# A change to a kernel

A Trainium2 kernel in Tile for eight cores. Each change is traced through the code before it is run; then its result is given, and at the end why.

## The inputs

From the reference program:

~~~python
kernel_name = 'mk_pixart_seq_d1_seqx_r2_67aa4b'
~~~

The reference program's inputs, by name, type and shape, before any split over the cores:

~~~text
x: bfloat16 [16, 1024, 512]
ctx_1024: bfloat16 [16, 64, 512]
cond_1024: bfloat16 [16, 512]
L0_xcond_Wq: bfloat16 [512, 512]
L0_xcond_bq: bfloat16 [512]
L0_xcond_Wkv: bfloat16 [512, 1024]
L0_xcond_bkv: bfloat16 [1024]
L0_xcond_Wp: bfloat16 [512, 512]
L0_xcond_bp: bfloat16 [512]
L0_xcond_Wss_q: bfloat16 [512, 1024]
L0_xcond_bss_q: bfloat16 [1024]
L0_xcond_Wss_kv: bfloat16 [512, 1024]
L0_xcond_bss_kv: bfloat16 [1024]
~~~

## The kernel

This version passes the check below.

~~~python
from concourse import mybir, bass
from concourse.libnrt import PhysicalAddress, fabric_of
from concourse.kernels.custom_comms.mesh import tile_mesh_allgather_device
from concourse.masks import make_identity
BF = mybir.dt.bfloat16
F32 = mybir.dt.float32
ALL = ("core_a", "core_b", "hbm")
ACTF = mybir.ActivationFunctionType
ALU = mybir.AluOpType
ENG = mybir.EngineType
CHUNKS = [[(0, 0, 2)], [(0, 2, 4)], [(0, 6, 2), (1, 0, 2)], [(1, 2, 4)], [(1, 6, 2)]]
NF = [sum(n for _, _, n in ch) for ch in CHUNKS]
NCH = len(CHUNKS)
SAFE = 1e30
def input_shard_spec():
    return {"x": (ALL, None, None), "ctx_1024": (ALL, None, None),
            "L0_xcond_Wss_q": (None, ALL), "L0_xcond_Wss_kv": (None, ALL),
            "L0_xcond_bss_q": (ALL,), "L0_xcond_bss_kv": (ALL,)}
def address(arm, rank):
    lg = arm.logical - arm.logical % 8 + rank
    for pnc in range(8):
        pa = PhysicalAddress(node_id=arm.pa.node_id, rid=arm.pa.rid, pnc=pnc)
        if pa.to_logical() == lg:
            return pa
    raise AssertionError("no such rank")
def engines(src, dst):
    return fabric_of("TRN2").reachable_engines(src.rid, src.pnc // 2, dst.rid, dst.pnc // 2)
GRAINS = [(0, 0, 1), (0, 1, 1)] + [(c, f, 2) for c in range(1, NCH - 1) for f in (0, 2)] + [(NCH - 1, 0, 1), (NCH - 1, 1, 1)]
def place(c, f):
    for b, f0, n in CHUNKS[c]:
        if f < n:
            return b, f0 + f
        f -= n
ORDER = [
    "S1 V0 X T0 T1 T2 T3 A0 Q0 A1 q1 n P0 Q2 P1 q3 x N0 V1",
    "S1 T0 T1 T2 T3 S2 A0 n S3 Q0 A1 A2 q1 A3 q2 Q3 N0 P0 P1 x",
    "S1 T0 T1 T2 T3 S2 A0 p2 n S3 Q0 A1 p3 A2 q1 A3 q2 Q3 N0 P0 P1 x",
    "S1 T0 T1 T2 T3 S2 A0 p2 S3 Q0 A1 p3 A2 q1 A3 q2 Q3 N0 P0 P1",
    "S1 p2 A0 A1 p3 w12 P0 P1",
]
def dview(t, b, f, n):
    return t[b, :, :].rearrange("(p f) d -> p f d", p=128)[:, f:f + n]
def kernel(tc, ins, outs):
    nc = tc.nc
    out = outs[0]
    x, ctx, cond = ins["x"], ins["ctx_1024"], ins["cond_1024"]
    W = {k[9:]: v for k, v in ins.items() if k.startswith("L0_xcond_")}
    SC = 1.0 / (32.0 ** 0.5)
    RG = [list(range(8))]
    with tc.sbuf_pool(name="const", bufs=1) as cp, \
         tc.sbuf_pool(name="work", bufs=2) as wk, \
         tc.sbuf_pool(name="small", bufs=2) as sm, \
         tc.psum_pool(name="ps_mm", bufs=2) as pmm, \
         tc.psum_pool(name="ps_s", bufs=1) as pss, \
         tc.psum_pool(name="ps_o", bufs=2) as pso:
        land = [cp.tile([128, 7, n, 512], BF, name=f"land{i}") for i, (c, f, n) in enumerate(GRAINS)]
        xt = [cp.tile([128, NF[c], 512], BF, name=f"x{c}") for c in range(NCH)]
        wq = cp.tile([128, 4, 512], BF, name="wq")
        wk_ = cp.tile([128, 4, 512], BF, name="wk_")
        wv = cp.tile([128, 4, 512], BF, name="wv")
        wp = cp.tile([128, 4, 512], BF, name="wp")
        kT = cp.tile([128, 4, 2, 64], BF, name="kT")
        vd = [cp.tile([128, 512], BF, name=f"v{b}") for b in range(2)]
        ident = cp.tile([128, 128], BF, name="ident")
        ones = cp.tile([128, 32], BF, name="ones")
        bcol = cp.tile([128, 8], F32, name="bcol")
        bpb = cp.tile([128, 512], BF, name="bpb")
        bvb = cp.tile([128, 512], BF, name="bvb")
        eps = cp.tile([128, 1], F32, name="eps")
        cs = cp.tile([16, 512], BF, name="cs")
        wss = [cp.tile([128, 4, 128], BF, name=f"wss{i}") for i in range(2)]
        bss = cp.tile([128, 2], BF, name="bss")
        brow = cp.tile([8, 128], BF, name="brow")
        cx = cp.tile([128, 512], BF, name="cx")
        mine = cp.tile([128, 2, 16], F32, name="mine")
        every = cp.tile([128, 8, 2, 16], F32, name="every")
        ss = cp.tile([128, 8, 2, 2], F32, name="ss")
        sums = cp.tile([128, NCH, 2, 4], F32, name="sums")
        okay = cp.tile([128, 8], BF, name="okay")
        okays = cp.tile([128, 8, 8], BF, name="okays")
        def load_x(c, lo, n):
            return nc.sync.dma_start(out=xt[c][:, lo:lo + n], in_=dview(x, *place(c, lo), n))
        pid = nc.vector.partition_id()
        table = nc.scalar.preload_act_table_set("natural_log_exp_and_others")
        nc.sync.dma_start(out=cs[:], in_=cond[:, :])
        for i, n in enumerate(("Wss_kv", "Wss_q")):
            nc.sync.dma_start(out=wss[i][:], in_=W[n][:, :].rearrange("(p k) n -> p k n", k=4))
        load_x(0, 0, 2)
        nc.sync.dma_start(out=cx[:], in_=ctx[:, :, :].rearrange("b k d -> (b k) d"))
        with tc.issue_after(table.ins):
            nc.scalar.dma_start(out=bss[:, 0:1], in_=W["bss_kv"][:].rearrange("(p o) -> p o", o=1))
            nc.scalar.dma_start(out=bss[:, 1:2], in_=W["bss_q"][:].rearrange("(p o) -> p o", o=1))
            nc.scalar.dma_start(out=brow[0:4], in_=W["bq"][:].rearrange("(r p) -> r p", p=128))
            nc.scalar.dma_start(out=brow[4:8], in_=W["bkv"][0:512].rearrange("(r p) -> r p", p=128))
        make_identity(nc, ident[:])
        nc.vector.memset(ones[:], 1.0)
        nc.vector.memset(eps[:], 1e-5)
        nc.gpsimd.memset(sums[:], 0.0)
        def rstd(o, v):
            nc.scalar.activation(o, v, ACTF.Ln, bias=eps[:])
            nc.scalar.activation(o, o, ACTF.Exp, scale=-0.5)
        def warm(n):
            t = pso.tile([128, 512], F32, name="warm", tag="oz")
            for i in range(n):
                nc.tensor.matmul(t[:, 0:128], ident[:], ident[:], start=True, stop=True)
        def softmax_is_safe(cc):
            good = sm.tile([128, NCH * 8], F32, name="good", bufs=1)
            count = sm.tile([128, 1], F32, name="count", bufs=1)
            nc.vector.tensor_scalar(good[:], sums[:].rearrange("p c i u -> p (c i u)"), SAFE, 0.0, ALU.is_le, ALU.add, accum_out=count[:])
            nc.vector.tensor_copy(okay[:], count[:].broadcast_to([128, 8]))
            cc.remote_dma_broadcast_einops(okays[:], okay[:], remote_sem=cc.sems[len(GRAINS)], repeat="R p f -> S p R f",
                                           local_sem=cc.sems[len(GRAINS) + 1])
            cc.wait_inc(cc.sems[len(GRAINS)], 16, acquire=[okays[:]])
            cc.wait_inc(cc.sems[len(GRAINS) + 1], nc.gpsimd.remote_dma_broadcast_local_sem_inc, acquire_for_writing=[okay[:]],
                        block_collective=True)
        def all_safe():
            tot = pso.tile([128, 8], F32, name="tot", tag="oz")
            nc.tensor.matmul(tot[0:32], ones[:], okays[:, :, 0], start=True, stop=True)
            one = sm.tile([1, 1], F32, name="one", bufs=1)
            nc.vector.tensor_reduce(one[:], tot[0:1], mybir.AxisListType.X, ALU.add)
            flag = sm.tile([1, 1], mybir.dt.int32, name="flag", bufs=1)
            nc.vector.tensor_copy(flag[:], one[:])
            return nc.values_load(flag[0:1, 0:1])
        def with_true_max():
            half = nc.dram_tensor("redone", [2, 1024, 512], BF)
            full = nc.dram_tensor("redone_all", [16, 1024, 512], BF)
            for c in range(NCH):
                xf = xt[c]
                for f in range(0, NF[c], 2):
                    load_x(c, f, 2)
                n = Norm(c)
                n.stats(*range(NF[c]))
                n.rstd(0, NF[c])
                n.apply(*range(NF[c]))
                xT = wk.tile([128, 4, 512], BF, name="xT", bufs=1)
                qT = wk.tile([128, 4, 512], BF, name="qT")
                onT = wk.tile([128, 4, 512], BF, name="onT")
                transposes(c, n.xn, xT, 0, 1, 2, 3)
                for g in range(4):
                    qproj(c, xT, qT, g)
                for f in range(NF[c]):
                    b = place(c, f)[0]
                    rows = slice(f * 128, f * 128 + 128)
                    o = pso.tile([128, 2, 512], F32, name="o", tag="oz")
                    for jp in range(2):
                        S = pss.tile([128, 2, 512], F32, name="Sq", tag="S")
                        for g in range(4):
                            for ji in range(2):
                                j = 2 * jp + ji
                                nc.tensor.matmul(S[:, ji, g * 64:g * 64 + 64], qT[32 * j:32 * j + 32, g, rows], kT[32 * j:32 * j + 32, g, b],
                                                 start=True, stop=True, tile_position=(32 * j, 0))
                        Sv = S[:, :, 0:256].rearrange("p a (g k) -> p a g k", k=64)
                        m = sm.tile([128, 2, 4], F32, name="m", bufs=1)
                        z = sm.tile([128, 2, 4], F32, name="z", bufs=1)
                        e = sm.tile([128, 2, 4, 64], F32, name="e", bufs=1)
                        p = sm.tile([128, 2, 4, 64], BF, name="p", bufs=1)
                        pT = sm.tile([128, 2, 2, 128], BF, name="pT", bufs=1)
                        nc.vector.tensor_reduce(m[:], Sv, mybir.AxisListType.X, ALU.max)
                        for a in range(2):
                            nc.vector.tensor_tensor(e[:, a], Sv[:, a], m[:, a].unsqueeze(2).broadcast_to([128, 4, 64]), ALU.subtract)
                        nc.scalar.activation(e[:], e[:], ACTF.Exp, scale=SC)
                        nc.vector.tensor_reduce(z[:], e[:], mybir.AxisListType.X, ALU.add)
                        nc.vector.reciprocal(z[:], z[:])
                        for a in range(2):
                            nc.vector.tensor_tensor(p[:, a], e[:, a], z[:, a].unsqueeze(2).broadcast_to([128, 4, 64]), ALU.mult)
                        tp = pmm.tile([128, 2, 2, 128], BF, name="pt", tag="mm")
                        for ji in range(2):
                            for gp in range(2):
                                nc.tensor.transpose(tp[:, ji, gp], p[:, ji, 2 * gp:2 * gp + 2].rearrange("p a k -> p (a k)"), ident[:])
                        nc.vector.tensor_copy(pT[:], tp[:])
                        for ji in range(2):
                            j = 2 * jp + ji
                            for gp in range(2):
                                for gi in range(2):
                                    hd = (2 * gp + gi) * 4 + j
                                    nc.tensor.matmul(o[32 * j:32 * j + 32, gi, gp * 128:gp * 128 + 128],
                                                     vd[b][64 * gi:64 * gi + 64, hd * 32:hd * 32 + 32], pT[64 * gi:64 * gi + 64, ji, gp],
                                                     start=True, stop=True, tile_position=(64 * gi, 32 * j))
                    for gi in range(2):
                        nc.vector.tensor_copy(onT[:].rearrange("p (gp gi) n -> p gi gp n", gi=2)[:, gi, :, rows],
                                              o[:, gi, 0:256].rearrange("p (gp n) -> p gp n", gp=2))
                project(c, onT, *range(NF[c]))
                for f in range(0, NF[c], 2):
                    nc.sync.dma_start(out=dview(half, *place(c, f), 2), in_=xf[:, f:f + 2])
            tile_mesh_allgather_device(tc, full[:, :, :], half[:, :, :], replica_groups=RG)
            nc.sync.dma_start(out=out[:, :, :], in_=full[:, :, :])
        class Norm:
            def __init__(self, c):
                self.c = c
                self.st = sm.tile([128, 4, 6], F32, name="lst")
                self.mv = sm.tile([128, 4, 2], F32, name="lmv")
                self.rs = sm.tile([128, 4], F32, name="lrs")
                self.xn = wk.tile([128, 4, 512], BF, name="xn")
            def stats(self, *fs):
                for f in fs:
                    nc.vector.bn_stats(self.st[:, f], xt[self.c][:, f])
                for f in fs:
                    nc.vector.bn_aggr(self.mv[:, f], self.st[:, f])
            def rstd(self, lo, hi):
                rstd(self.rs[:, lo:hi], self.mv[:, lo:hi, 1])
            def apply(self, *fs):
                for f in fs:
                    nc.vector.tensor_scalar(self.xn[:, f], xt[self.c][:, f], self.mv[:, f, 0:1], self.rs[:, f:f + 1], ALU.subtract, ALU.mult)
                    nc.gpsimd.tensor_tensor(xt[self.c][:, f], xt[self.c][:, f], bpb[:], ALU.add)
        def transposes(c, xn, xT, *ks, act=()):
            for k in ks:
                tp = pmm.tile([128, 512], BF, name="tp", tag="mm")
                for f in range(NF[c]):
                    nc.tensor.transpose(tp[:, f * 128:(f + 1) * 128], xn[:, f, k * 128:(k + 1) * 128], ident[:])
                at = 0
                for b, _, n in CHUNKS[c]:
                    o, i = xT[:, k, at:at + n * 128], tp[:, at:at + n * 128]
                    s, t = ss[:, k, 1, b:b + 1], ss[:, 4 + k, 1, b:b + 1]
                    at += n * 128
                    if k in act:
                        nc.scalar.activation(o, i, ACTF.Identity, bias=t, scale=s)
                    else:
                        nc.vector.tensor_scalar(o, i, s, t, ALU.mult, ALU.add)
        def qproj(c, xT, qT, g, dve=False):
            n = NF[c] * 128
            pq = pmm.tile([128, 512], F32, name="pq", tag="mm")
            for k in range(4):
                nc.tensor.matmul(pq[:, 0:n], wq[:, k, g * 128:(g + 1) * 128], xT[:, k, 0:n], start=(k == 0), stop=(k == 3))
            if dve:
                return nc.vector.tensor_scalar(qT[:, g, 0:n], pq[:, 0:n], bcol[:, g:g + 1], None, ALU.add)
            else:
                return nc.scalar.activation(qT[:, g, 0:n], pq[:, 0:n], ACTF.Identity, bias=bcol[:, g:g + 1])
        def scores(c, qT, E, u):
            w = NF[c] * 64
            ng, jp = 512 // w, u % 2
            S = pss.tile([128, 2, 512], F32, name="S")
            for gi in range(ng):
                g = u // 2 * ng + gi
                for h in range(2):
                    b = place(c, h * NF[c] // 2)[0]
                    for j in (2 * jp, 2 * jp + 1):
                        nc.tensor.matmul(S[64 * h:64 * h + 64, j % 2, gi * w:gi * w + w], kT[32 * j:32 * j + 32, g, b],
                                         qT[32 * j:32 * j + 32, g, w * h:w * h + w],
                                         start=True, stop=True, tile_position=(32 * j, 64 * h))
            E[u] = wk.tile([128, 2, 512], BF, name=f"E{u}", bufs=1)
            nc.scalar.activation(E[u][:].rearrange("p a n -> p (a n)"), S[:].rearrange("p a n -> p (a n)"), ACTF.Exp, scale=SC,
                                 accum_out=sums[:, c, 0, u:u + 1])
        def attend(c, E, onT, a):
            w = NF[c] * 64
            ng, ns = 256 // w, 512 // w
            oz = pso.tile([128, 2, 512], F32, name="oz")
            for z in (1, 0):
                for gi in range(ng):
                    g = a * ng + gi
                    for j in range(4):
                        for h in range(2):
                            b = place(c, h * NF[c] // 2)[0]
                            hd = g * 4 + j
                            lhs = ones[64 * h:64 * h + 64, :] if z else vd[b][64 * h:64 * h + 64, hd * 32:hd * 32 + 32]
                            nc.tensor.matmul(oz[32 * j:32 * j + 32, h, z * 256 + gi * w:z * 256 + gi * w + w], lhs,
                                             E[2 * (g // ns) + j // 2][64 * h:64 * h + 64, j % 2, g % ns * w:g % ns * w + w],
                                             start=True, stop=True, tile_position=(64 * h, 32 * j))
            rz = sm.tile([128, 2, 256], F32, name="rz")
            nc.scalar.activation(rz[:], oz[:, :, 256:512], ACTF.Ln)
            nc.scalar.activation(rz[:], rz[:], ACTF.Exp, scale=-1.0, accum_out=sums[:, c, 1, a:a + 1])
            split = "p h (g n) -> p h g n"
            return nc.vector.tensor_tensor(onT[:, a * ng:a * ng + ng, 0:2 * w].rearrange("p g (h n) -> p h g n", h=2),
                                           oz[:, :, 0:256].rearrange(split, g=ng), rz[:].rearrange(split, g=ng), ALU.mult)
        def project(c, onT, *fs):
            for f in fs:
                po = pmm.tile([128, 512], F32, name="po", tag="mm")
                for g in range(4):
                    nc.tensor.matmul(po[:], onT[:, g, f * 128:(f + 1) * 128], wp[:, g], start=(g == 0), stop=(g == 3))
                nc.vector.tensor_tensor(xt[c][:, f], po[:], xt[c][:, f], ALU.add)
        def send(cc, i):
            c, lo, n = GRAINS[i]
            b, f = place(c, lo)
            for arm in tc.SwitchCoreId([ENG.Pool, ENG.SP], n=128):
                r = arm.logical % 8
                own = xt[c][:, lo:lo + n]
                if r == 0:
                    if i == 0:
                        cc.wait_entry_barrier(synchronizes=[l[:] for l in land])
                    nc.sync.dma_start(out=dview(out, b, f, n), in_=own)
                    cnt = sum(engines(address(arm, s), arm.pa).bit_count() for s in range(1, 8))
                    cc.wait_inc(cc.sems[i], cnt, acquire=[land[i][:]])
                    for s in range(1, 8):
                        nc.sync.dma_start(out=dview(out, 2 * s + b, f, n), in_=land[i][:, s - 1])
                else:
                    pa = address(arm, 0)
                    cc.remote_dma(land[i][:, r - 1], own, remote_sem=cc.sems[i], pid=pa.pnc, routing_id=pa.rid,
                                  dma_engine_mask=engines(arm.pa, pa))
        with tc.manual_schedule(engines={ENG.PE, ENG.Activation, ENG.DVE}):
            n0 = Norm(0)
            with tc.collective(replica_groups=RG, shared_outs=[every[:]], sems=2) as cc:
                recv, sent = cc.sems
                tcn = pmm.tile([128, 4, 16], BF, name="tcn", tag="mm")
                for k in range(4):
                    nc.tensor.transpose(tcn[:, k], cs[:].rearrange("b (p k) -> b k p", k=4)[:, k], ident[0:16, 0:16])
                sg = sm.tile([128, 4, 16], F32, name="sg", bufs=1)
                sil = sm.tile([128, 4, 16], BF, name="sil", bufs=1)
                nc.scalar.activation(sg[:], tcn[:], ACTF.Exp, scale=-1.0)
                nc.scalar.activation(sg[:], sg[:], ACTF.Ln, bias=1.0)
                nc.scalar.activation(sg[:], sg[:], ACTF.Exp, scale=-1.0)
                nc.vector.tensor_tensor(sil[:], tcn[:], sg[:], ALU.mult)
                pst = pmm.tile([128, 2, 16], F32, name="pst", tag="mm")
                for i in range(2):
                    for k in range(4):
                        nc.tensor.matmul(pst[:, i], wss[i][:, k], sil[:, k], start=(k == 0), stop=(k == 3))
                done = nc.vector.tensor_tensor(mine[:], pst[:], bss[:].unsqueeze(2).broadcast_to([128, 2, 16]), ALU.add)
                cc.remote_dma_broadcast_einops(every[:].rearrange("p r i b -> p r (i b)"), mine[:].rearrange("p i b -> p (i b)"),
                                               remote_sem=recv, repeat="R p f -> S p R f", local_sem=sent)
                cc.wait_inc(recv, 16, acquire=[every[:]])
                cc.wait_inc(sent, nc.gpsimd.remote_dma_broadcast_local_sem_inc, acquire_for_writing=[mine[:]], block_collective=True)
                first = nc.sync.dma_start(out=wq[:], in_=W["Wq"][:, :].rearrange("(k p) n -> p k n", p=128))
                tc.add_manual_dep(first.ins, done.ins.name, mybir.DependencyInfo(mybir.DependencyClass.Sync, mybir.DependencyReason.DATA),
                                  reason="loads behind the exchange")
                with tc.issue_after(first.ins):
                    nc.sync.dma_start(out=wk_[:], in_=W["Wkv"][:, 0:512].rearrange("(k p) n -> p k n", p=128))
                    nc.sync.dma_start(out=wv[:], in_=W["Wkv"][:, 512:1024].rearrange("(k p) n -> p k n", p=128))
                    load_x(1, 0, 2)
                    load_x(1, 2, 2)
                    nc.sync.dma_start(out=bvb[:], in_=W["bkv"][512:1024].partition_broadcast(128))
                    nc.sync.dma_start(out=wp[:], in_=W["Wp"][:, :].rearrange("(k p) n -> p k n", p=128))
                    nc.sync.dma_start(out=bpb[:], in_=W["bp"][:].partition_broadcast(128))
                    for c in range(2, NCH):
                        for f in range(0, NF[c], 2):
                            load_x(c, f, 2)
            st = sm.tile([128, 6], F32, name="st", bufs=1)
            mv = sm.tile([128, 2], F32, name="mv", bufs=1)
            rs = sm.tile([128, 1], F32, name="rs", bufs=1)
            nm = sm.tile([128, 1], F32, name="nm", bufs=1)
            cn = sm.tile([128, 512], BF, name="cn", bufs=1)
            n0.stats(0, 1)
            n0.rstd(0, 2)
            warm(25)
            nc.vector.bn_stats(st[:], cx[:])
            nc.vector.bn_aggr(mv[:], st[:])
            rstd(rs[:], mv[:, 1:2])
            nc.vector.tensor_copy(ss[:], every[:, :, :, bass.ds(pid * 2, 2)])
            nc.vector.tensor_scalar(ss[:, 0:4], ss[:, 0:4], 1.0, None, ALU.add)
            skv, tkv = sm.tile([128, 8], F32, name="skv", bufs=1), sm.tile([128, 8], F32, name="tkv", bufs=1)
            nc.vector.tensor_copy(skv[:].rearrange("p (k b) -> p k b", b=2), ss[:, 0:4, 0])
            nc.vector.tensor_copy(tkv[:].rearrange("p (k b) -> p k b", b=2), ss[:, 4:8, 0])
            nc.vector.scalar_tensor_tensor(nm[:], mv[:, 0:1], -1.0, rs[:], ALU.mult, ALU.mult)
            nc.scalar.activation(cn[:], cx[:], ACTF.Identity, bias=nm[:], scale=rs[:])
            tcx = pss.tile([128, 4, 2, 64], BF, name="tcx", tag="S")
            for k in range(4):
                nc.tensor.transpose(tcx[:, k].rearrange("p b n -> p (b n)"), cn[:, k * 128:(k + 1) * 128], ident[:])
            n0.apply(0, 1)
            tb = pmm.tile([128, 8], BF, name="tb", tag="mm")
            nc.tensor.transpose(tb[:], brow[:], ident[0:8, 0:8])
            warm(12)
            xkf = sm.tile([128, 8, 64], F32, name="xkf", bufs=1)
            xkT = sm.tile([128, 4, 2, 64], BF, name="xkT", bufs=1)
            flat = "p k b n -> p (k b) n"
            nc.vector.tensor_copy(bcol[:], tb[:])
            nc.vector.tensor_tensor(xkf[:], tcx[:].rearrange(flat), skv[:].unsqueeze(2).broadcast_to([128, 8, 64]), ALU.mult)
            xT = wk.tile([128, 4, 512], BF, name="xT", bufs=1)
            transposes(0, n0.xn, xT, 0, 1, act=(0, 2))
            nc.vector.tensor_tensor(xkT[:].rearrange(flat), xkf[:], tkv[:].unsqueeze(2).broadcast_to([128, 8, 64]), ALU.add)
            transposes(0, n0.xn, xT, 2, 3, act=(0, 2))
            pk = pso.tile([128, 4, 2, 64], F32, name="pk", tag="oz")
            for g in range(4):
                for k in range(4):
                    nc.tensor.matmul(pk[:, g], wk_[:, k, g * 128:(g + 1) * 128], xkT[:, k], start=(k == 0), stop=(k == 3))
            qT = wk.tile([128, 4, 512], BF, name="qT")
            nc.vector.tensor_tensor(kT[:].rearrange("p g b n -> p g (b n)"), pk[:].rearrange("p g b n -> p g (b n)"),
                                    bcol[:, 4:8].unsqueeze(2).broadcast_to([128, 4, 128]), ALU.add)
            for g in range(3):
                qproj(0, xT, qT, g, dve=g == 1)
            last = qproj(0, xT, qT, 3, dve=True)
            E = {}
        with tc.manual_schedule(engines={ENG.PE}):
            scores(0, qT, E, 0)
            def values(b):
                pv = pso.tile([128, 512], F32, name="pv", tag="oz")
                for k in range(4):
                    for t in range(2):
                        nc.tensor.matmul(pv[64 * t:64 * t + 64], xkT[:, k, b], wv[:, k], start=(k == 0), stop=(k == 3),
                                         tile_position=(0, 64 * t))
                nc.vector.tensor_tensor(vd[b][:], pv[:], bvb[:], ALU.add)
            n = Norm(1)
            with tc.issue_after(last.ins):
                n.stats(0, 1, 2, 3)
            n.rstd(0, 4)
            norms = {1: n}
            with tc.collective(replica_groups=RG, shared_outs=[l[:] for l in land] + [okays[:]], sems=len(GRAINS) + 2) as cc:
                left = {i: n for i, (c, lo, n) in enumerate(GRAINS)}
                prev = None
                def proj(c, onT, f):
                    project(c, onT, f)
                    for i, (gc, lo, n) in enumerate(GRAINS):
                        if gc == c and lo <= f < lo + n:
                            left[i] -= 1
                            if not left[i]:
                                send(cc, i)
                for c in range(NCH):
                    onT = wk.tile([128, 4, 512], BF, name="onT")
                    if c + 1 < NCH:
                        nx = norms[c + 1]
                        xT = wk.tile([128, 4, 512], BF, name="xT", bufs=1)
                        qN = wk.tile([128, 4, 512], BF, name="qT")
                    for op in ORDER[c].split():
                        op, i = op[0], int(op[1:] or 0)
                        if op == "S":
                            scores(c, qT, E, i)
                        elif op == "A":
                            m = attend(c, E, onT, i)
                            if c == NCH - 1 and i == 1:
                                softmax_is_safe(cc)
                        elif op == "P":
                            proj(c, onT, i)
                        elif op == "p":
                            proj(c - 1, prev, i)
                        elif op == "T":
                            transposes(c + 1, nx.xn, xT, i)
                        elif op in "Qq":
                            qproj(c + 1, xT, qN, i, dve=op == "q")
                        elif op == "N":
                            scores(c + 1, qN, E, i)
                        elif op == "V":
                            values(i)
                        elif op == "X":
                            nx.apply(*range(NF[c + 1]))
                        elif op == "n":
                            norms[c + 2] = n = Norm(c + 2)
                            with tc.issue_after(m.ins):
                                n.stats(*range(NF[c + 2]))
                            n.rstd(0, NF[c + 2])
                        elif op == "x":
                            n.apply(*range(NF[c + 2]))
                        elif op == "w":
                            warm(i)
                    prev, qT = onT, qN
        safe = all_safe()
        with tc.If(safe != 8 * 128 * NCH * 8):
            with_true_max()
~~~

## The check

Each version is built for the chip and then run in the instruction-level simulator with its race detector on. The run must end, and the outputs must be finite and agree with the reference within bounds. A version can fail by a data race, a semaphore race, a deadlock, NaN or inf, wrong values, a read of memory that it has not written, or a refusal by the build. The simulator fills memory that was never written with NaN and refuses most reads of bytes that still belong to an earlier tile. Tile gives a tile its slot at its first write; tiles of one tag take their slots in the order in which the code first writes them, while other ready work may be reordered; a deadlock over slots is found when the kernel is built.

## Change 1, to the kernel above

~~~diff
--- before.py
+++ after.py
@@ -32,7 +32,7 @@
             return b, f0 + f
         f -= n
 ORDER = [
-    "S1 V0 X T0 T1 T2 T3 A0 Q0 A1 q1 n P0 Q2 P1 q3 x N0 V1",
+    "S1 V0 A0 A1 X T0 T1 T2 T3 Q0 P0 P1 n q1 Q2 q3 N0 V1 x",
     "S1 T0 T1 T2 T3 S2 A0 n S3 Q0 A1 A2 q1 A3 q2 Q3 N0 P0 P1 x",
     "S1 T0 T1 T2 T3 S2 A0 p2 n S3 Q0 A1 p3 A2 q1 A3 q2 Q3 N0 P0 P1 x",
     "S1 T0 T1 T2 T3 S2 A0 p2 S3 Q0 A1 p3 A2 q1 A3 q2 Q3 N0 P0 P1",
@@ -87,6 +87,7 @@
             nc.sync.dma_start(out=wss[i][:], in_=W[n][:, :].rearrange("(p k) n -> p k n", k=4))
         load_x(0, 0, 2)
         nc.sync.dma_start(out=cx[:], in_=ctx[:, :, :].rearrange("b k d -> (b k) d"))
+        nc.sync.dma_start(out=wq[:], in_=W["Wq"][:, :].rearrange("(k p) n -> p k n", p=128))
         with tc.issue_after(table.ins):
             nc.scalar.dma_start(out=bss[:, 0:1], in_=W["bss_kv"][:].rearrange("(p o) -> p o", o=1))
             nc.scalar.dma_start(out=bss[:, 1:2], in_=W["bss_q"][:].rearrange("(p o) -> p o", o=1))
@@ -303,15 +304,39 @@
                     for k in range(4):
                         nc.tensor.matmul(pst[:, i], wss[i][:, k], sil[:, k], start=(k == 0), stop=(k == 3))
                 done = nc.vector.tensor_tensor(mine[:], pst[:], bss[:].unsqueeze(2).broadcast_to([128, 2, 16]), ALU.add)
+                st = sm.tile([128, 6], F32, name="st", bufs=1)
+                mv = sm.tile([128, 2], F32, name="mv", bufs=1)
+                rs = sm.tile([128, 1], F32, name="rs", bufs=1)
+                nm = sm.tile([128, 1], F32, name="nm", bufs=1)
+                cn = sm.tile([128, 512], BF, name="cn", bufs=1)
+                tb = pso.tile([128, 8], BF, name="tb", tag="oz")
+                nc.tensor.transpose(tb[:], brow[:], ident[0:8, 0:8])
+                warm(28)
+                n0.stats(0, 1)
+                n0.rstd(0, 2)
+                nc.vector.bn_stats(st[:], cx[:])
+                nc.vector.bn_aggr(mv[:], st[:])
+                rstd(rs[:], mv[:, 1:2])
+                n0.apply(0, 1)
+                nc.vector.scalar_tensor_tensor(nm[:], mv[:, 0:1], -1.0, rs[:], ALU.mult, ALU.mult)
+                nc.vector.tensor_copy(bcol[:], tb[:])
+                nc.scalar.activation(cn[:], cx[:], ACTF.Identity, bias=nm[:], scale=rs[:])
+                tps = [pmm.tile([128, 2, 256], BF, name=f"tp{i}", tag="mm") for i in range(2)]
+                for k in range(4):
+                    for f in range(2):
+                        nc.tensor.transpose(tps[k // 2][:, k % 2, f * 128:(f + 1) * 128], n0.xn[:, f, k * 128:(k + 1) * 128], ident[:])
+                tcx = pss.tile([128, 4, 2, 64], BF, name="tcx", tag="S")
+                for k in range(4):
+                    nc.tensor.transpose(tcx[:, k].rearrange("p b n -> p (b n)"), cn[:, k * 128:(k + 1) * 128], ident[:])
                 cc.remote_dma_broadcast_einops(every[:].rearrange("p r i b -> p r (i b)"), mine[:].rearrange("p i b -> p (i b)"),
                                                remote_sem=recv, repeat="R p f -> S p R f", local_sem=sent)
                 cc.wait_inc(recv, 16, acquire=[every[:]])
                 cc.wait_inc(sent, nc.gpsimd.remote_dma_broadcast_local_sem_inc, acquire_for_writing=[mine[:]], block_collective=True)
-                first = nc.sync.dma_start(out=wq[:], in_=W["Wq"][:, :].rearrange("(k p) n -> p k n", p=128))
-                tc.add_manual_dep(first.ins, done.ins.name, mybir.DependencyInfo(mybir.DependencyClass.Sync, mybir.DependencyReason.DATA),
+                arrived = nc.vector.tensor_copy(ss[:], every[:, :, :, bass.ds(pid * 2, 2)])
+                first = nc.sync.dma_start(out=wk_[:], in_=W["Wkv"][:, 0:512].rearrange("(k p) n -> p k n", p=128))
+                tc.add_manual_dep(first.ins, arrived.ins.name, mybir.DependencyInfo(mybir.DependencyClass.Sync, mybir.DependencyReason.DATA),
                                   reason="loads behind the exchange")
                 with tc.issue_after(first.ins):
-                    nc.sync.dma_start(out=wk_[:], in_=W["Wkv"][:, 0:512].rearrange("(k p) n -> p k n", p=128))
                     nc.sync.dma_start(out=wv[:], in_=W["Wkv"][:, 512:1024].rearrange("(k p) n -> p k n", p=128))
                     load_x(1, 0, 2)
                     load_x(1, 2, 2)
@@ -321,49 +346,28 @@
                     for c in range(2, NCH):
                         for f in range(0, NF[c], 2):
                             load_x(c, f, 2)
-            st = sm.tile([128, 6], F32, name="st", bufs=1)
-            mv = sm.tile([128, 2], F32, name="mv", bufs=1)
-            rs = sm.tile([128, 1], F32, name="rs", bufs=1)
-            nm = sm.tile([128, 1], F32, name="nm", bufs=1)
-            cn = sm.tile([128, 512], BF, name="cn", bufs=1)
-            n0.stats(0, 1)
-            n0.rstd(0, 2)
-            warm(25)
-            nc.vector.bn_stats(st[:], cx[:])
-            nc.vector.bn_aggr(mv[:], st[:])
-            rstd(rs[:], mv[:, 1:2])
-            nc.vector.tensor_copy(ss[:], every[:, :, :, bass.ds(pid * 2, 2)])
             nc.vector.tensor_scalar(ss[:, 0:4], ss[:, 0:4], 1.0, None, ALU.add)
-            skv, tkv = sm.tile([128, 8], F32, name="skv", bufs=1), sm.tile([128, 8], F32, name="tkv", bufs=1)
-            nc.vector.tensor_copy(skv[:].rearrange("p (k b) -> p k b", b=2), ss[:, 0:4, 0])
-            nc.vector.tensor_copy(tkv[:].rearrange("p (k b) -> p k b", b=2), ss[:, 4:8, 0])
-            nc.vector.scalar_tensor_tensor(nm[:], mv[:, 0:1], -1.0, rs[:], ALU.mult, ALU.mult)
-            nc.scalar.activation(cn[:], cx[:], ACTF.Identity, bias=nm[:], scale=rs[:])
-            tcx = pss.tile([128, 4, 2, 64], BF, name="tcx", tag="S")
+            xT = wk.tile([128, 4, 512], BF, name="xT", bufs=1)
             for k in range(4):
-                nc.tensor.transpose(tcx[:, k].rearrange("p b n -> p (b n)"), cn[:, k * 128:(k + 1) * 128], ident[:])
-            n0.apply(0, 1)
-            tb = pmm.tile([128, 8], BF, name="tb", tag="mm")
-            nc.tensor.transpose(tb[:], brow[:], ident[0:8, 0:8])
-            warm(12)
-            xkf = sm.tile([128, 8, 64], F32, name="xkf", bufs=1)
+                s, t = ss[:, k, 1, 0:1], ss[:, 4 + k, 1, 0:1]
+                if k % 2:
+                    nc.vector.tensor_scalar(xT[:, k, 0:256], tps[k // 2][:, k % 2], s, t, ALU.mult, ALU.add)
+                else:
+                    nc.scalar.activation(xT[:, k, 0:256], tps[k // 2][:, k % 2], ACTF.Identity, bias=t, scale=s)
             xkT = sm.tile([128, 4, 2, 64], BF, name="xkT", bufs=1)
-            flat = "p k b n -> p (k b) n"
-            nc.vector.tensor_copy(bcol[:], tb[:])
-            nc.vector.tensor_tensor(xkf[:], tcx[:].rearrange(flat), skv[:].unsqueeze(2).broadcast_to([128, 8, 64]), ALU.mult)
-            xT = wk.tile([128, 4, 512], BF, name="xT", bufs=1)
-            transposes(0, n0.xn, xT, 0, 1, act=(0, 2))
-            nc.vector.tensor_tensor(xkT[:].rearrange(flat), xkf[:], tkv[:].unsqueeze(2).broadcast_to([128, 8, 64]), ALU.add)
-            transposes(0, n0.xn, xT, 2, 3, act=(0, 2))
+            for k in range(4):
+                for b in range(2):
+                    nc.vector.tensor_scalar(xkT[:, k, b], tcx[:, k, b], ss[:, k, 0, b:b + 1], ss[:, 4 + k, 0, b:b + 1], ALU.mult, ALU.add)
+            qT = wk.tile([128, 4, 512], BF, name="qT")
+            qproj(0, xT, qT, 0)
+            qproj(0, xT, qT, 1, dve=True)
             pk = pso.tile([128, 4, 2, 64], F32, name="pk", tag="oz")
             for g in range(4):
                 for k in range(4):
                     nc.tensor.matmul(pk[:, g], wk_[:, k, g * 128:(g + 1) * 128], xkT[:, k], start=(k == 0), stop=(k == 3))
-            qT = wk.tile([128, 4, 512], BF, name="qT")
             nc.vector.tensor_tensor(kT[:].rearrange("p g b n -> p g (b n)"), pk[:].rearrange("p g b n -> p g (b n)"),
                                     bcol[:, 4:8].unsqueeze(2).broadcast_to([128, 4, 128]), ALU.add)
-            for g in range(3):
-                qproj(0, xT, qT, g, dve=g == 1)
+            qproj(0, xT, qT, 2)
             last = qproj(0, xT, qT, 3, dve=True)
             E = {}
         with tc.manual_schedule(engines={ENG.PE}):
~~~

### Trace

1. The hunks in order, without judgement.
   - `ORDER[0]`: `A0 A1` move before `X T0..T3`, `P0 P1` come before `n`, and `x` goes last. Touches tags `oz`, `mm`, `S`, `E0/E1`, `rz`, `xn`.
   - Top loads: the `wq` DMA moves to the start of the sync queue.
   - First collective: `st, mv, rs, nm, cn` and the `tb` transpose (tag `oz`) move in. So do `warm(28)`, `n0.stats`, `n0.rstd`, `n0.apply(0, 1)`, the `bcol` copy, two `tps` tiles (tag `mm`, [128,2,256] BF) and `tcx` (tag `S`). All of these stand ahead of the broadcast.
   - The `ss` copy becomes `arrived`. The `wk_` load becomes `first`, with its manual dependency on `arrived`.
   - After the collective: old norm code, `skv`, `tkv`, `xkf` and the calls `transposes(0, ...)` go. The affine from `tps` and `tcx` is written out, and `qproj` 0 and 1 precede `pk`.

2. Order list, chunk 0. Can `A0 A1` run this early? `scores(0, qT, E, 0)` stands before the loop and `S1` writes `E[1]`. With NF=2, `w`=128, `ng`=2 and `ns`=4, so attend a=0 covers g=0,1 and a=1 covers g=2,3. The index `2*(g//4)+j//2` gives only E[0] and E[1]. `vd[place(0,0)[0]]` and `vd[place(0,1)[0]]` are both `vd[0]`, written by `V0`. `V1` is needed first by chunk 2, whose second half has b=1. `m` is set by A1 before `n` uses `m.ins`, and `n` is rebound to Norm(2) before `x`. This hunk closes.

3. `xn` has two slots: Norm(0), Norm(1), then Norm(2), whose first write is `x`. Norm(0).xn is last read by the transposes into `tps`, long before. Norm(1).xn is written by `X` and read by `T0..T3`. `lst`, `lmv` and `lrs` rotate the same way. No cycle appears.

4. `wq` moved up: its consumer `qproj` comes later in the code and sees the DMA as its writer. No other writer of `wq` remains, since the line in the collective is removed.

5. PSUM slots in the new prologue. `mm` (2 slots) takes `tcn`, `pst`, `tp0`, `tp1`. `tp0` follows the `sil` read of `tcn`; `tp1` follows `done`'s read of `pst`. The next `mm` tile is `pq` for g=0. It needs `tp0` released, and `tp0` is read by k=0 (ACT) and k=1 (DVE), both before any `qproj` evacuation on those engines. `pq` for g=1 needs `tp1`, read by k=2 and k=3, also earlier.
   - `oz` takes `tb`, `warm`, `pk`. `pk` needs `tb` or `warm` released, and the `bcol` copy releases `tb` before `arrived`. `tcx` in `S` is released by the eight `xkT` operations, before `scores`.
   - Banks: `mm` 2, `S` 2, `oz` 2 slots of 2, total 8. The PE, ACT and DVE orders contain no backward wait.

6. New operands. The DVE `tensor_scalar` on `tps[k//2][:, k%2]` has one PSUM tensor input and two SBUF fp32 pointer scalars, output in SBUF. The `xkT` operations have the same form on 64 columns. The PSUM writes here are transposes in bf16, the input dtype, contiguous with even counts, so each pair is an aligned word. The Trainium skill's PSUM page lets VectorE and ScalarE read any dtype there.

7. `arrived` reads `every` after `cc.wait_inc(recv, 16, acquire=[every[:]])`, as traced. `tensor_scalar(ss[:, 0:4], ...)` follows on DVE through a tracked write. `first` waits on `arrived`, which waits on the exchange, which waits on `done`. None of those need `wk_`, so the manual dependency forms no loop by itself.

8. Moved reads: who writes each operand before it? `cx`, `xt[0]`, `brow`, `ident` and `eps` are all loaded or set above the collective. `n0.apply(0, 1)` is the remaining one, and its body has a second line:
   `nc.gpsimd.tensor_tensor(xt[self.c][:, f], xt[self.c][:, f], bpb[:], ALU.add)`.
   Is `bpb` written before this? The only writer is `nc.sync.dma_start(out=bpb[:], in_=W["bp"][:].partition_broadcast(128))`, inside `with tc.issue_after(first.ins):`. The two hunks leave three lines untouched between `load_x(1, 2, 2)` and `for c in range(2, NCH)`: `bvb`, `wp` and `bpb`. So that load is still there and was not hoisted.

9. Order on the old code: the collective block with the `bpb` load was traced first, then `n0.apply(0, 1)` after it, so the add had a read-after-write edge on the DMA. In the new code `n0.apply(0, 1)` is traced ahead of the broadcast, and the `bpb` DMA after it. The edge becomes write-after-read: the DMA must follow the add.

10. Could the add still happen to run late, after the DMA? GpSimd is not in the `manual_schedule` set, yet the recorded dependency puts the read first, so no legal reordering repairs it. The DMA is further behind `first`, which waits on `arrived` and the whole exchange. `bpb` is a `const` tile with bufs=1, and no earlier memset touches it.

11. First trip, f=0: GpSimd reads all 128x512 bf16 elements of `bpb`, 1024 bytes per partition, none ever written. The second trip, f=1, repeats this. The sum would go into `xt[0]`, then through `project` into the output of chunk 0 on every core. The tile also has no slot at that point, since its first write lies later. Whether the builder or the simulator reports that read first, the printed lines do not say.

12. Remaining places: `X` (Norm(1)) and `x` (Norm(2) onward) add `bpb` after its load and are sound. `with_true_max` comes later still. No further fault was met in the rest.

13. Weighing: one fault, certain on every schedule, is that the `bpb` add in `n0.apply(0, 1)` precedes the only write of `bpb`. The expected first report is a read of memory never written. NaN reaching `xt[0]` is the consequence and the nearest rival label, with a refusal by the builder over a tile without a slot behind it.

Verdict before the run: it reads memory that it has not written, or goes out of bounds (chance of passing: 4 in 100).

### Result

The version read memory that it had not written, or went out of bounds.

~~~text
concourse.bass_interp.WorkerFailure: Worker process crashed during simulation: 1 (exit code 1), 2 (exit code 1), 3 (exit code 1), 5 (exit code 1), 6 (exit code 1), 7 (exit code 1), 8 (exit code 1)
Worker 1 raised RuntimeError: Attempt to read data for sbuf tensor bpb_137 (id: 31) accessed memory that's uninitialized
(The other workers' errors are in this exception's `raised`, and on stderr.)
~~~

## Trying a fix

Steps 8 to 11 found this fault: `bpb_137`, named by worker 1, is the `bpb` tile that the Pool add in `n0.apply(0, 1)` reads before its only load. The repair loads it above the collective, beside `wq`; this keeps the hoisted apply whole.

~~~diff
--- before.py
+++ after.py
@@ -89,4 +89,5 @@
         nc.sync.dma_start(out=cx[:], in_=ctx[:, :, :].rearrange("b k d -> (b k) d"))
         nc.sync.dma_start(out=wq[:], in_=W["Wq"][:, :].rearrange("(k p) n -> p k n", p=128))
+        nc.sync.dma_start(out=bpb[:], in_=W["bp"][:].partition_broadcast(128))
         with tc.issue_after(table.ins):
             nc.scalar.dma_start(out=bss[:, 0:1], in_=W["bss_kv"][:].rearrange("(p o) -> p o", o=1))
@@ -343,5 +344,4 @@
                     nc.sync.dma_start(out=bvb[:], in_=W["bkv"][512:1024].partition_broadcast(128))
                     nc.sync.dma_start(out=wp[:], in_=W["Wp"][:, :].rearrange("(k p) n -> p k n", p=128))
-                    nc.sync.dma_start(out=bpb[:], in_=W["bp"][:].partition_broadcast(128))
                     for c in range(2, NCH):
                         for f in range(0, NF[c], 2):
~~~

The load is now traced before every `bpb` add, so each add waits for its bytes, and the early adds depend on nothing from the exchange, so Pool cannot wait in a circle in front of the broadcast. No tile is added and no space total changes. What remains is a fault that the crash hid, in the reordered chunk 0; the trace found that chunk sound. Chance of passing: 87 in 100.

The patched version passed the check.

The run confirms that hoisting the `bpb` load cures the fault: both early adds now follow its only write. It was not run on a chip. The patch keeps the hoisted `n0.apply(0, 1)` but gives up holding this one load behind `first` and the exchange. The other place to mend is the add itself, which could be split from `apply` and traced after the load. The two hunks are one move.

## Why change 1 failed

The code itself decides this: an operand that the kernel itself fills must have a writer traced before its reader, because Tile draws its edges from the traced order. Before the change, the `bpb` adds of `n0.apply(0, 1)` stood after the collective block that holds the load, and so waited for it.

By the code a chip would be harmed (not run): the add would put stale SBUF bytes into `xt[0]`, which `project` carries into the output.

The trace in hindsight. Step 8 decided it, by finding the second line of `apply` and the lone `bpb` load left in place; steps 9 and 10 turned that into a certain order.

Step 11 says "The tile also has no slot at that point"; still, the simulator attempted the read on an SBUF tensor, so the build had given it memory. This settles the doubts left open in steps 11 and 13. The build did not refuse the kernel, and the read itself was reported, ahead of any NaN in an output.

Step 1 misplaces the `wq` load: it stands behind five earlier loads on the sync queue, not at its start; nothing turns on this. Step 12 found no second fault, and the patched version passed with all the other moved lines kept. No step rested on left-out lines.

To carry over. When a call to a helper is hoisted above other code, check everything that the helper's whole body reads, side updates included, for a writer traced before the new place of the call.
